# Eight-step graph ODE layer with layer norm, as binomial matrix powers

A Trainium2 kernel in raw Bass, and a series of changes to it. Each change is traced through the code, then its result is given.

The kernel handles samples of 512 nodes by 128 features in groups of GB = 4. Start-up builds the scaled adjacency L, its transposed powers LT, L2T and L3T, the weight powers R, the coefficient blocks C and a bias. Most operands are split into a float32r high part, made by the scalar engine, and a low part, made by the vector engine or GpSimd, and `product` issues three matmuls per pair. Per sample the vector engine normalises, and the tensor engine transposes into psT, forms two products in psZ and the coefficient products in the four banks of psW; per group `make_y1` and `make_y` reuse psW, and the results are added into xs and stored. The order comes from named semaphores, waited at fixed counts or at counts computed from the tile, sample or group index.

## The inputs

The reference program's inputs, by name, type and shape:

~~~text
x: float32 [16, 512, 128]
adj: float32 [512, 512]
L0_gnn_alpha_train: float32 [512]
L0_gnn_w: float32 [128, 128]
L0_gnn_d: float32 [128]
L0_gnn_fc_in_w: float32 [128, 128]
L0_gnn_fc_in_b: float32 [128]
~~~

## The kernel

This version passes the check below.

~~~python
from contextlib import ExitStack
from math import comb
import concourse.bass as bass
from concourse import mybir
ALU = mybir.AluOpType
ACT = mybir.ActivationFunctionType
AX = mybir.AxisListType
F32 = mybir.dt.float32
F32R = mybir.dt.float32r
P = 128
STEPS = 8
DT = 1.0 / STEPS
EPS = 1e-5
GB = 4
def build(nc, x, adj, alpha, w, d, fc_w, fc_b, out):
    B, N, D = x.shape
    T = N // P
    G = B // GB
    assert D == P and N == T * P and GB * D == 512 and N == 512 and B == G * GB
    place = {3 * (2 - c) + s: (s, c) for s in range(3) for c in range(3)}
    x_dram = x.rearrange("b (p t) d -> b p (t d)", t=T)
    out_dram = out.rearrange("(g b) (p t) d -> g t p b d", b=GB, t=T)
    adj_dram = adj.rearrange("(p t) m -> t p m", t=T)
    with ExitStack() as ctx:
        def sb(name, shape, dt=F32):
            return ctx.enter_context(nc.sbuf_tensor(name, shape, dt))
        def psum(name, shape):
            return ctx.enter_context(nc.psum_tensor(name, shape, F32))
        def sem(name):
            return ctx.enter_context(nc.semaphore(name))
        def pair(name, shape):
            return sb(name + "_hi", shape, F32R), sb(name + "_lo", shape, F32R)
        xs = sb("xs", [P, B, T, D])
        ident = sb("ident", [P, P])
        dt_ident = sb("dt_ident", [P, P])
        ones, unused = sb("ones", [P, 1]), sb("unused", [P, 2])
        sel = sb("sel", [P, 4])
        adj_sb = sb("adj_sb", [P, T, N])
        alpha_sb = sb("alpha_sb", [P, T])
        exp_alpha = sb("exp_alpha", [P, T])
        gate = sb("gate", [P, T])
        diag = sb("diag", [P, T])
        L = sb("L", [P, T, T, P])
        L_hi, L_lo = pair("L", [P, T, T, P])
        LT_hi, LT_lo = pair("LT", [P, T, N])
        L2T_hi, L2T_lo = pair("L2T", [P, T, N])
        L3T_hi, L3T_lo = pair("L3T", [P, T, N])
        w_sb = sb("w_sb", [P, P])
        d_sb = sb("d_sb", [P, 1])
        d_clip = sb("d_clip", [P, 1])
        wT = sb("wT", [P, P])
        wTd = sb("wTd", [P, P])
        fc_sb = sb("fc_sb", [P, P])
        b_sb = sb("b_sb", [P, 1])
        R = sb("R", [P, STEPS + 1, P])
        C = sb("C", [P, 3, 3 * P])
        C_hi, C_lo = pair("C", [P, 3, 3 * P])
        u_col = sb("u_col", [P, T, 3])
        u_split = sb("u_split", [P, T, P], F32R)
        u_rows = sb("u_rows", [P, N])
        g_col = sb("g_col", [P, P])
        g_rows = sb("g_rows", [P, P])
        bias = sb("bias", [P, T * D])
        stats = sb("stats", [P, T, 6])
        halves, halves_apart, apart_sq = sb("halves", [P, T, 2]), sb("halves_apart", [P, T]), sb("apart_sq", [P, T])
        mean = sb("mean", [P, T])
        var_eps, std, rstd0, newton, rstd = (sb(n, [P, T]) for n in ("var_eps", "std", "rstd0", "newton", "rstd"))
        normed = [sb(f"normed{n}", [P, T, D]) for n in range(2)]
        x0 = [pair(f"x0_{n}", [P, T, D]) for n in range(2)]
        srcT = [[pair(f"src{s}T_{n}", [P, N]) for s in range(3)] for n in range(2)]
        q2_hi, q2_lo = pair("q2", [P, T, GB, D])
        r1 = adj_sb[:].rearrange("p t (b d) -> p t b d", b=GB)
        y1_sum = [sb(f"y1_sum{n}", [P, GB * D]) for n in range(2)]
        y1_hi, y1_lo = (a[:].rearrange("p t c q -> p t (c q)") for a in (L_hi, L_lo))
        psW = psum("psW", [P, T, 512])
        psZ = psum("psZ", [P, 2, 512])
        psT = psum("psT", [P, 512])
        psS = psum("psS", [P, 512])
        adj_in = [sem(f"adj_in{t}") for t in range(T)]
        alpha_in, w_in, d_in, fc_in, b_in = (sem(n) for n in ("alpha_in", "w_in", "d_in", "fc_in", "b_in"))
        x_in = [sem(f"x_in{j}") for j in range(GB)]
        zeros_set, ident_set, sel_set, dt_ident_set = (sem(n) for n in ("zeros_set", "ident_set", "sel_set", "dt_ident_set"))
        ones_set, u_zero = sem("ones_set"), sem("u_zero")
        exp_set, gate_chain, gate_set = sem("exp_set"), sem("gate_chain"), sem("gate_set")
        L_scaled, L_set, L_hi_set, L_lo_set = sem("L_scaled"), sem("L_set"), sem("L_hi_set"), sem("L_lo_set")
        LT_done, LT_hi_set, LT_lo_set = sem("LT_done"), sem("LT_hi_set"), sem("LT_lo_set")
        L2T_done, L2T_hi_set, L2T_lo_set = sem("L2T_done"), sem("L2T_hi_set"), sem("L2T_lo_set")
        L3T_done, L3T_hi_set, L3T_lo_set = sem("L3T_done"), sem("L3T_hi_set"), sem("L3T_lo_set")
        d_set, wT_done, wTd_set = sem("d_set"), sem("wT_done"), sem("wTd_set")
        R_done, R_set = sem("R_done"), sem("R_set")
        FR_done, FR_set, C_sum, C_hi_set, C_lo_set = sem("FR_done"), sem("FR_set"), sem("C_sum"), sem("C_hi_set"), sem("C_lo_set")
        g_done, g_set, g_rows_done, g_rows_set = sem("g_done"), sem("g_set"), sem("g_rows_done"), sem("g_rows_set")
        u_chain, u_split_set, u_rows_done, u_rows_set = sem("u_chain"), sem("u_split_set"), sem("u_rows_done"), sem("u_rows_set")
        u_cols_done, bias_done, bias_set = sem("u_cols_done"), sem("bias_done"), sem("bias_set")
        ln_chain, std_set, normed_set, x0_hi_set, x0_lo_set = sem("ln_chain"), sem("std_set"), sem("normed_set"), sem("x0_hi_set"), sem("x0_lo_set")
        xT_done, xT_hi_set, xT_lo_set = sem("xT_done"), sem("xT_hi_set"), sem("xT_lo_set")
        z_done, z_hi_set, z_lo_set = sem("z_done"), sem("z_hi_set"), sem("z_lo_set")
        c_done, q2_lo_set, c_hi_set, c_lo_set, bias_added = sem("c_done"), sem("q2_lo_set"), sem("c_hi_set"), sem("c_lo_set"), sem("bias_added")
        y1_done, y1_sum_set, y1_hi_set, y1_lo_set = sem("y1_done"), sem("y1_sum_set"), sem("y1_hi_set"), sem("y1_lo_set")
        y_done, y_set, stored = sem("y_done"), sem("y_set"), sem("stored")
        LN = 9
        LN_VAR = 5
        block = ctx.enter_context(nc.Block())
        @block.sync
        def _(sp):
            sp.dma_start(alpha_sb[:], alpha.rearrange("(p t) -> p t", t=T)).then_inc(alpha_in, 16)
            sp.dma_start(adj_sb[:, 0, :], adj_dram[0]).then_inc(adj_in[0], 16)
            sp.dma_start(w_sb[:], w).then_inc(w_in, 16)
            sp.dma_start(adj_sb[:, 1, :], adj_dram[1]).then_inc(adj_in[1], 16)
            sp.dma_start(d_sb[:], d.rearrange("(p o) -> p o", o=1)).then_inc(d_in, 16)
            for t in range(2, T):
                sp.dma_start(adj_sb[:, t, :], adj_dram[t]).then_inc(adj_in[t], 16)
            for j in range(GB):
                sp.dma_start(xs[:, j, :, :], x_dram[j]).then_inc(x_in[j], 16)
            with sp.Fori(1, G) as g:
                for j in range(GB):
                    sp.wait_ge(x_in[j], 16 * g)
                    sp.dma_start(xs[:, bass.ds(GB * g + j, 1), :, :],
                                 x_dram[bass.ds(GB * g + j, 1)].rearrange("o p n -> (o p) n")).then_inc(x_in[j], 16)
            with sp.Fori(0, G) as g:
                for t in range(T):
                    sp.wait_ge(y_set, T * g + t + 1)
                    sp.dma_start(out_dram[bass.ds(g, 1), t].rearrange("o p b d -> (o p) b d"),
                                 xs[:, bass.ds(GB * g, GB), t, :]).then_inc(stored, 16)
            sp.wait_ge(stored, 16 * G * T)
        @block.gpsimd
        def _(pool):
            nc.gpsimd.memset(ident[:], 0.0).then_inc(zeros_set, 1)
            nc.gpsimd.memset(sel[:], 0.0).then_inc(zeros_set, 1)
            pool.wait_ge(zeros_set, 2)
            nc.gpsimd.affine_select(out=ident[:], in_=ident[:], compare_op=ALU.not_equal, fill=1.0, base=0,
                                    pattern=[[-1, P]], channel_multiplier=1).then_inc(ident_set, 1)
            for o in (0, 3):
                if o:
                    pool.wait_ge(sel_set, 1)
                nc.gpsimd.affine_select(out=sel[:], in_=sel[:], compare_op=ALU.not_equal, fill=1.0, base=-32 - o,
                                        pattern=[[-1, 4]], channel_multiplier=1).then_inc(sel_set, 1)
            pool.wait_ge(ident_set, 1)
            nc.gpsimd.tensor_scalar(dt_ident[:], ident[:], DT, 0.0, ALU.mult, ALU.add).then_inc(dt_ident_set, 1)
            for t in range(T):
                pool.wait_ge(L_hi_set, t + 1)
                nc.gpsimd.tensor_tensor(L_lo[:, t], L[:, t], L_hi[:, t].bitcast(F32), ALU.subtract).then_inc(L_lo_set, 1)
            def group(g):
                for j in range(GB):
                    pool.wait_ge(c_lo_set, 2 * (GB * g + j) + 2)
                    xb = xs[:, bass.ds(GB * g + j, 1), :, :].rearrange("p o t d -> p (o t d)")
                    nc.gpsimd.tensor_tensor(xb, xb, bias[:], ALU.add).then_inc(bias_added, 1)
            pool.wait_ge(bias_set, 1)
            with pool.Fori(0, G) as g:
                group(g)
        @block.scalar
        def _(act):
            act.wait_ge(ones_set, 1)
            nc.scalar.activation(unused[:, 0:1], ones[:], ACT.Exp)
            act.dma_start(fc_sb[:], fc_w).then_inc(fc_in, 16)
            act.dma_start(b_sb[:], fc_b.rearrange("(p o) -> p o", o=1)).then_inc(b_in, 16)
            act.wait_ge(alpha_in, 16)
            nc.scalar.activation(exp_alpha[:], alpha_sb[:], ACT.Exp, scale=-1.0).then_inc(exp_set, 1)
            nc.scalar.activation(unused[:, 1:2], ones[:], ACT.Sqrt)
            def power_of_r(n, lo, hi):
                act.wait_ge(R_done, n)
                nc.scalar.activation(R[:, lo:hi, :], psS[:, 0:(hi - lo) * P], ACT.Copy).then_inc(R_set, 1)
            def split_L(t):
                act.wait_ge(L_set, t + 1)
                nc.scalar.activation(L_hi[:, t], L[:, t], ACT.Copy).then_inc(L_hi_set, 1)
            def power_hi(done, count, hi, hi_set, t):
                act.wait_ge(done, count)
                nc.scalar.activation(hi[:, t, :], psW[:, t, :], ACT.Copy).then_inc(hi_set, 1)
            def fr_scaled(n):
                act.wait_ge(FR_done, n + 1)
                for j in range(3 * n, 3 * n + 3):
                    s, c = place[8 - j]
                    ins = nc.scalar.activation(C[:, s, c * P:(c + 1) * P], psS[:, (j - 3 * n) * P:(j - 3 * n + 1) * P],
                                               ACT.Copy, scale=float(comb(8, j)))
                ins.then_inc(FR_set, 1)
            def deviation(i):
                act.wait_ge(ln_chain, LN * i + LN_VAR)
                nc.scalar.activation(std[:], var_eps[:], ACT.Sqrt).then_inc(std_set, 1)
            def x0_hi(i, n):
                act.wait_ge(normed_set, i + 1)
                if not (isinstance(i, int) and i < 2):
                    act.wait_ge(z_done, 2 * i - 2)
                nc.scalar.activation(x0[n][0][:], normed[n][:], ACT.Relu).then_inc(x0_hi_set, 1)
            def xT_hi(i, n):
                act.wait_ge(xT_done, i + 1)
                nc.scalar.activation(srcT[n][0][0][:], psT[:], ACT.Relu).then_inc(xT_hi_set, 1)
            def z_hi(i, n, s):
                act.wait_ge(z_done, 2 * i + s)
                nc.scalar.activation(srcT[n][s][0][:], psZ[:, s - 1, :], ACT.Copy).then_inc(z_hi_set, 1)
            def c_hi(i, j):
                for h in range(2):
                    act.wait_ge(c_done, 2 * i + h + 1)
                    nc.scalar.activation(q2_hi[:, 2 * h:2 * h + 2, j, :], psW[:, 2 * h:2 * h + 2, 0:P], ACT.Copy)
                    nc.scalar.activation(r1[:, 2 * h:2 * h + 2, j, :], psW[:, 2 * h:2 * h + 2, P:2 * P],
                                         ACT.Copy).then_inc(c_hi_set, 1)
            def y1_hi_part(g):
                for t in range(T):
                    act.wait_ge(y1_sum_set, T * g + t + 1)
                    nc.scalar.activation(y1_hi[:, t], y1_sum[t % 2][:], ACT.Copy).then_inc(y1_hi_set, 1)
            def group(g, last=False):
                xT_hi(GB * g + 2, 0)
                z_hi(GB * g + 2, 0, 1)
                z_hi(GB * g + 2, 0, 2)
                c_hi(GB * g + 1, 1)
                xT_hi(GB * g + 3, 1)
                z_hi(GB * g + 3, 1, 1)
                z_hi(GB * g + 3, 1, 2)
                if not last:
                    deviation(GB * g + 4)
                c_hi(GB * g + 2, 2)
                if not last:
                    x0_hi(GB * g + 4, 0)
                    deviation(GB * g + 5)
                c_hi(GB * g + 3, 3)
                if not last:
                    x0_hi(GB * g + 5, 1)
                    deviation(GB * g + 6)
                    xT_hi(GB * g + 4, 0)
                    z_hi(GB * g + 4, 0, 1)
                    z_hi(GB * g + 4, 0, 2)
                    x0_hi(GB * g + 6, 0)
                    deviation(GB * g + 7)
                y1_hi_part(g)
                if not last:
                    xT_hi(GB * g + 5, 1)
                    z_hi(GB * g + 5, 1, 1)
                    z_hi(GB * g + 5, 1, 2)
                    x0_hi(GB * g + 7, 1)
                    c_hi(GB * g + 4, 0)
            split_L(0)
            power_of_r(1, 1, 2)
            split_L(1)
            split_L(2)
            power_of_r(2, 2, 3)
            split_L(3)
            for t in range(T):
                power_hi(LT_done, 1, LT_hi, LT_hi_set, t)
            power_of_r(3, 3, 5)
            deviation(0)
            x0_hi(0, 0)
            power_hi(L2T_done, 1, L2T_hi, L2T_hi_set, 0)
            power_of_r(4, 5, 9)
            power_hi(L2T_done, 2, L2T_hi, L2T_hi_set, 1)
            fr_scaled(0)
            deviation(1)
            x0_hi(1, 1)
            power_hi(L2T_done, 3, L2T_hi, L2T_hi_set, 2)
            fr_scaled(1)
            power_hi(L2T_done, 4, L2T_hi, L2T_hi_set, 3)
            fr_scaled(2)
            xT_hi(0, 0)
            z_hi(0, 0, 1)
            for t in range(T):
                power_hi(L3T_done, t + 1, L3T_hi, L3T_hi_set, t)
                if t == 2:
                    act.wait_ge(C_sum, STEPS)
                    nc.scalar.activation(C_hi[:], C[:], ACT.Copy).then_inc(C_hi_set, 1)
            deviation(2)
            z_hi(0, 0, 2)
            x0_hi(2, 0)
            xT_hi(1, 1)
            z_hi(1, 1, 1)
            z_hi(1, 1, 2)
            deviation(3)
            x0_hi(3, 1)
            c_hi(0, 0)
            with act.Fori(0, G - 1) as g:
                group(g)
            group(G - 1, last=True)
        @block.tensor
        def _(pe):
            def product(o, a, b, start, stop):
                nc.tensor.matmul(o, a[0], b[0], start=start, stop=False)
                nc.tensor.matmul(o, a[0], b[1], start=False, stop=False)
                return nc.tensor.matmul(o, a[1], b[0], start=False, stop=stop)
            def power_tile(b_hi, b_lo, t):
                for k in range(T):
                    ins = product(psW[:, t, :], (L_hi[:, k, t, :], L_lo[:, k, t, :]), (b_hi[:, k, :], b_lo[:, k, :]),
                                  k == 0, k == T - 1)
                return ins
            def transpose_x(i, n):
                pe.wait_ge(normed_set, i + 1)
                if not (isinstance(i, int) and i < 1):
                    pe.wait_ge(xT_lo_set, i)
                for t in range(T):
                    ins = nc.tensor.transpose(psT[:, t * P:(t + 1) * P], normed[n][:, t, :], ident[:])
                ins.then_inc(xT_done, 1)
            def make_z(i, n, s):
                if s == 1:
                    pe.wait_ge(x0_lo_set, i + 1)
                if not (isinstance(i, int) and i < 1):
                    pe.wait_ge(z_lo_set, 2 * i - 2 + s)
                lsT_hi, lsT_lo = (LT_hi, LT_lo) if s == 1 else (L2T_hi, L2T_lo)
                for m in range(T):
                    ins = product(psZ[:, s - 1, :], (x0[n][0][:, m, :], x0[n][1][:, m, :]),
                                  (lsT_hi[:, m, :], lsT_lo[:, m, :]), m == 0, m == T - 1)
                ins.then_inc(z_done, 1)
            def make_c(i, j, n):
                pe.wait_ge(xT_lo_set, i + 1)
                pe.wait_ge(z_lo_set, 2 * i + 2)
                for t in range(T):
                    if t % 2 == 0 and j > 0:
                        pe.wait_ge(c_lo_set, 2 * i - 1 + t // 2)
                    if t % 2 == 0 and j == 0 and not (isinstance(i, int) and i == 0):
                        pe.wait_ge(y_set, i - 2 + t)
                    nodes = slice(t * P, (t + 1) * P)
                    for s in range(3):
                        ins = product(psW[:, t, 0:3 * P], (srcT[n][s][0][:, nodes], srcT[n][s][1][:, nodes]),
                                      (C_hi[:, s, :], C_lo[:, s, :]), s == 0, s == 2)
                    if t % 2 == 1:
                        ins.then_inc(c_done, 1)
            def make_y1(g):
                for t in range(T):
                    if t % 2 == 0:
                        pe.wait_ge(c_lo_set, 2 * GB * g + 2 * GB - 1 + t // 2)
                    nodes = slice(t * P, (t + 1) * P)
                    for m in range(T):
                        if t == 0 and m % 2 == 0:
                            pe.wait_ge(q2_lo_set, 2 * GB * g + 2 * GB - 1 + m // 2)
                        ins = product(psW[:, t, :], (L3T_hi[:, m, nodes], L3T_lo[:, m, nodes]),
                                      (q2_hi[:, m], q2_lo[:, m]), m == 0, m == T - 1)
                    ins.then_inc(y1_done, 1)
            def make_y(g):
                for t in range(T):
                    nodes = slice(t * P, (t + 1) * P)
                    for m in range(T):
                        if t == 0:
                            pe.wait_ge(y1_lo_set, T * g + m + 1)
                        ins = product(psW[:, t, :], (L3T_hi[:, m, nodes], L3T_lo[:, m, nodes]),
                                      (y1_hi[:, m], y1_lo[:, m]), m == 0, m == T - 1)
                    ins.then_inc(y_done, 1)
            def group(g, last=False):
                transpose_x(GB * g + 2, 0)
                make_z(GB * g + 2, 0, 1)
                make_z(GB * g + 2, 0, 2)
                make_c(GB * g + 1, 1, 1)
                transpose_x(GB * g + 3, 1)
                make_z(GB * g + 3, 1, 1)
                make_z(GB * g + 3, 1, 2)
                make_c(GB * g + 2, 2, 0)
                make_c(GB * g + 3, 3, 1)
                if not last:
                    transpose_x(GB * g + 4, 0)
                    make_z(GB * g + 4, 0, 1)
                    make_z(GB * g + 4, 0, 2)
                make_y1(g)
                if not last:
                    transpose_x(GB * g + 5, 1)
                    make_z(GB * g + 5, 1, 1)
                    make_z(GB * g + 5, 1, 2)
                make_y(g)
                if not last:
                    make_c(GB * g + 4, 0, 0)
            def u_times(b_hi, b_lo):
                for n, (b, m) in enumerate([(b, m) for b in (b_hi, b_lo) for m in range(T)]):
                    ins = nc.tensor.matmul(psS[:], u_split[:, m, :], b[:, m, :], start=(n == 0), stop=(n == 2 * T - 1))
                ins.then_inc(u_rows_done, 1)
            def u_columns():
                for t in range(T):
                    ins = nc.tensor.matmul(psS[:, 4 * t:4 * t + 4], u_rows[:, t * P:(t + 1) * P], sel[:],
                                           start=True, stop=True)
                ins.then_inc(u_cols_done, 1)
            def power_of_r(n, by, lo, hi):
                pe.wait_ge(R_set, n)
                nc.tensor.matmul(psS[:, 0:(hi - lo) * P], R[:, by, :], R[:, lo:hi, :], start=True,
                                 stop=True).then_inc(R_done, 1)
            def transpose_l(t):
                pe.wait_ge(L_set, t + 1)
                for m in range(T):
                    ins = nc.tensor.transpose(psW[:, m, t * P:(t + 1) * P], L[:, t, m, :], ident[:])
                if t == T - 1:
                    ins.then_inc(LT_done, 1)
            pe.wait_ge(ident_set, 1)
            pe.wait_ge(w_in, 16)
            nc.tensor.transpose(psS[:, 0:P], w_sb[:], ident[:]).then_inc(wT_done, 1)
            transpose_l(0)
            pe.wait_ge(wTd_set, 1)
            nc.tensor.matmul(psS[:, 0:P], wTd[:], wT[:], start=True, stop=True).then_inc(R_done, 1)
            transpose_l(1)
            transpose_l(2)
            power_of_r(1, 1, 1, 2)
            transpose_l(3)
            power_of_r(2, 2, 1, 3)
            pe.wait_ge(L_lo_set, T)
            pe.wait_ge(LT_lo_set, T)
            power_tile(LT_hi, LT_lo, 0).then_inc(L2T_done, 1)
            power_of_r(3, 4, 1, 5)
            power_tile(LT_hi, LT_lo, 1).then_inc(L2T_done, 1)
            pe.wait_ge(fc_in, 16)
            pe.wait_ge(R_set, 4)
            nc.tensor.matmul(psS[:, 0:P], fc_sb[:], ident[:], start=True, stop=True)
            nc.tensor.matmul(psS[:, P:3 * P], fc_sb[:], R[:, 1:3, :], start=True, stop=True).then_inc(FR_done, 1)
            for n in (1, 2):
                power_tile(LT_hi, LT_lo, n + 1).then_inc(L2T_done, 1)
                pe.wait_ge(FR_set, n)
                nc.tensor.matmul(psS[:, 0:3 * P], fc_sb[:], R[:, 3 * n:3 * n + 3, :], start=True,
                                 stop=True).then_inc(FR_done, 1)
            transpose_x(0, 0)
            make_z(0, 0, 1)
            pe.wait_ge(FR_set, 3)
            pe.wait_ge(b_in, 16)
            for j in range(1, STEPS + 1):
                ins = nc.tensor.matmul(psS[:, j:j + 1], R[:, j, :], b_sb[:], start=True, stop=True)
            ins.then_inc(g_done, 1)
            pe.wait_ge(L2T_lo_set, T)
            power_tile(L2T_hi, L2T_lo, 0).then_inc(L3T_done, 1)
            pe.wait_ge(g_set, 1)
            pe.wait_ge(u_split_set, 1)
            u_times(LT_hi, LT_lo)
            power_tile(L2T_hi, L2T_lo, 1).then_inc(L3T_done, 1)
            pe.wait_ge(u_rows_set, 1)
            nc.tensor.transpose(psS[:, 0:P], g_col[:], ident[:]).then_inc(g_rows_done, 1)
            power_tile(L2T_hi, L2T_lo, 2).then_inc(L3T_done, 1)
            pe.wait_ge(g_rows_set, 1)
            pe.wait_ge(sel_set, 2)
            u_columns()
            power_tile(L2T_hi, L2T_lo, 3).then_inc(L3T_done, 1)
            pe.wait_ge(u_split_set, 2)
            for t in range(T):
                ins = nc.tensor.transpose(psS[:, t * P:(t + 1) * P], u_split[:, t, :].bitcast(F32), ident[:])
            ins.then_inc(u_rows_done, 1)
            make_z(0, 0, 2)
            pe.wait_ge(u_rows_set, 2)
            pe.wait_ge(L3T_lo_set, T)
            u_times(L3T_hi, L3T_lo)
            transpose_x(1, 1)
            make_z(1, 1, 1)
            pe.wait_ge(u_rows_set, 3)
            u_columns()
            make_z(1, 1, 2)
            pe.wait_ge(u_split_set, 3)
            u_times(L3T_hi, L3T_lo)
            pe.wait_ge(C_lo_set, 1)
            make_c(0, 0, 0)
            pe.wait_ge(u_rows_set, 4)
            for t in range(T):
                ins = nc.tensor.matmul(psS[:, t * P:(t + 1) * P], u_rows[:, t * P:(t + 1) * P], g_rows[:],
                                       start=True, stop=True)
            ins.then_inc(bias_done, 1)
            with pe.Fori(0, G - 1) as g:
                group(g)
            group(G - 1, last=True)
        @block.vector
        def _(dve):
            def lo_part(lo, full, hi):
                return nc.vector.tensor_tensor(lo, full, hi.bitcast(F32), ALU.subtract)
            def power_lo(hi_set, hi, lo, lo_set, t):
                dve.wait_ge(hi_set, t + 1)
                lo_part(lo[:, t, :], psW[:, t, :], hi[:, t, :]).then_inc(lo_set, 1)
            def statistics(i, j, g):
                dve.wait_ge(x_in[j], 16 * g + 16)
                xb = xs[:, bass.ds(i, 1), :, :]
                for t in range(T):
                    ins = nc.vector.bn_stats(stats[:, t, :], xb[:, :, t, :].rearrange("p o d -> p (o d)"))
                ins.then_inc(ln_chain, 1)
                dve.wait_ge(ln_chain, LN * i + 1)
                nc.vector.tensor_tensor(halves[:], stats[:, :, 1:3], stats[:, :, 4:6], ALU.add)
                nc.vector.tensor_tensor(halves_apart[:], stats[:, :, 1], stats[:, :, 4],
                                        ALU.subtract).then_inc(ln_chain, 1)
                dve.wait_ge(ln_chain, LN * i + 2)
                nc.vector.tensor_scalar(mean[:], halves[:, :, 0], 0.5, None, ALU.mult)
                nc.vector.tensor_tensor(apart_sq[:], halves_apart[:], halves_apart[:], ALU.mult).then_inc(ln_chain, 1)
                dve.wait_ge(ln_chain, LN * i + 3)
                nc.vector.scalar_tensor_tensor(apart_sq[:], apart_sq[:], D / 4.0, halves[:, :, 1], ALU.mult,
                                               ALU.add).then_inc(ln_chain, 1)
                dve.wait_ge(ln_chain, LN * i + 4)
                nc.vector.tensor_scalar(var_eps[:], apart_sq[:], 1.0 / D, EPS, ALU.mult, ALU.add).then_inc(ln_chain, 1)
            def normalize(i, n):
                dve.wait_ge(std_set, i + 1)
                nc.vector.reciprocal(rstd0[:], std[:]).then_inc(ln_chain, 1)
                dve.wait_ge(ln_chain, LN * i + 6)
                nc.vector.tensor_tensor(newton[:], var_eps[:], rstd0[:], ALU.mult).then_inc(ln_chain, 1)
                dve.wait_ge(ln_chain, LN * i + 7)
                nc.vector.scalar_tensor_tensor(newton[:], newton[:], -0.5, rstd0[:], ALU.mult, ALU.mult).then_inc(ln_chain, 1)
                dve.wait_ge(ln_chain, LN * i + 8)
                nc.vector.scalar_tensor_tensor(rstd[:], newton[:], 1.5, rstd0[:], ALU.add, ALU.mult).then_inc(ln_chain, 1)
                dve.wait_ge(ln_chain, LN * i + 9)
                xb = xs[:, bass.ds(i, 1), :, :]
                if not (isinstance(i, int) and i < 2):
                    dve.wait_ge(xT_done, i - 1)
                    dve.wait_ge(x0_hi_set, i - 1)
                for t in range(T):
                    ins = nc.vector.tensor_scalar(normed[n][:, t, :], xb[:, :, t, :].rearrange("p o d -> p (o d)"),
                                                  mean[:, t:t + 1], rstd[:, t:t + 1], ALU.subtract, ALU.mult)
                ins.then_inc(normed_set, 1)
            def relu_lo(lo, full, hi):
                return nc.vector.scalar_tensor_tensor(lo, full, 0.0, hi.bitcast(F32), ALU.max, ALU.subtract)
            def x0_lo(i, n):
                dve.wait_ge(x0_hi_set, i + 1)
                relu_lo(x0[n][1][:], normed[n][:], x0[n][0][:]).then_inc(x0_lo_set, 1)
            def xT_lo(i, n):
                dve.wait_ge(xT_hi_set, i + 1)
                relu_lo(srcT[n][0][1][:], psT[:], srcT[n][0][0][:]).then_inc(xT_lo_set, 1)
            def z_lo(i, n, s):
                dve.wait_ge(z_hi_set, 2 * i + s)
                lo_part(srcT[n][s][1][:], psZ[:, s - 1, :], srcT[n][s][0][:]).then_inc(z_lo_set, 1)
            def c_lo(i, j):
                for h in range(2):
                    dve.wait_ge(c_hi_set, 2 * i + h + 1)
                    t2 = slice(2 * h, 2 * h + 2)
                    lo_part(q2_lo[:, t2, j, :], psW[:, t2, 0:P], q2_hi[:, t2, j, :]).then_inc(q2_lo_set, 1)
                    xb = xs[:, bass.ds(i, 1), t2, :].rearrange("p o t d -> p (o t) d")
                    nc.vector.tensor_tensor(xb, psW[:, t2, 2 * P:3 * P], xb, ALU.add).then_inc(c_lo_set, 1)
            def y1_lo_tile(g, t):
                dve.wait_ge(y1_hi_set, T * g + t + 1)
                lo_part(y1_lo[:, t], y1_sum[t % 2][:], y1_hi[:, t]).then_inc(y1_lo_set, 1)
            def y1_part(g):
                for t in range(T):
                    dve.wait_ge(y1_done, T * g + t + 1)
                    if t >= 2:
                        dve.wait_ge(y1_lo_set, T * g + t - 1)
                    nc.vector.tensor_tensor(y1_sum[t % 2][:], psW[:, t, :], r1[:, t].rearrange("p b d -> p (b d)"),
                                            ALU.add).then_inc(y1_sum_set, 1)
                    if t:
                        y1_lo_tile(g, t - 1)
                y1_lo_tile(g, T - 1)
            def y_part(g):
                dve.wait_ge(bias_added, GB * g + GB)
                for t in range(T):
                    dve.wait_ge(y_done, T * g + t + 1)
                    xg = xs[:, bass.ds(GB * g, GB), t, :]
                    nc.vector.tensor_tensor(xg, psW[:, t, :].rearrange("p (b d) -> p b d", b=GB), xg,
                                            ALU.add).then_inc(y_set, 1)
            def group(g, last=False):
                xT_lo(GB * g + 2, 0)
                z_lo(GB * g + 2, 0, 1)
                z_lo(GB * g + 2, 0, 2)
                c_lo(GB * g + 1, 1)
                xT_lo(GB * g + 3, 1)
                z_lo(GB * g + 3, 1, 1)
                z_lo(GB * g + 3, 1, 2)
                if not last:
                    statistics(GB * g + 4, 0, g + 1)
                c_lo(GB * g + 2, 2)
                if not last:
                    normalize(GB * g + 4, 0)
                    statistics(GB * g + 5, 1, g + 1)
                    x0_lo(GB * g + 4, 0)
                c_lo(GB * g + 3, 3)
                if not last:
                    normalize(GB * g + 5, 1)
                    statistics(GB * g + 6, 2, g + 1)
                    x0_lo(GB * g + 5, 1)
                    xT_lo(GB * g + 4, 0)
                    z_lo(GB * g + 4, 0, 1)
                    z_lo(GB * g + 4, 0, 2)
                    normalize(GB * g + 6, 0)
                    statistics(GB * g + 7, 3, g + 1)
                    x0_lo(GB * g + 6, 0)
                y1_part(g)
                if not last:
                    xT_lo(GB * g + 5, 1)
                    z_lo(GB * g + 5, 1, 1)
                    z_lo(GB * g + 5, 1, 2)
                    normalize(GB * g + 7, 1)
                    x0_lo(GB * g + 7, 1)
                y_part(g)
                if not last:
                    c_lo(GB * g + 4, 0)
            def split_u(n, block_u):
                dve.wait_ge(u_chain, n)
                o = 32 * block_u
                nc.vector.tensor_copy(u_split[:, :, o:o + 3], u_col[:]).then_inc(u_chain, 1)
                dve.wait_ge(u_chain, n + 1)
                lo_part(u_split[:, :, o + 3:o + 6], u_col[:], u_split[:, :, o:o + 3]).then_inc(u_split_set, 1)
            def keep_u_rows(done, block_to, block_from):
                dve.wait_ge(u_rows_done, done)
                to, fr = 32 * block_to, 32 * block_from
                nc.vector.tensor_copy(u_rows[to:to + 6, :], psS[fr:fr + 6, :]).then_inc(u_rows_set, 1)
            def make_l(t):
                dve.wait_ge(adj_in[t], 16)
                nc.vector.tensor_scalar(L[:, t], adj_sb[:, t, :].rearrange("p (q c) -> p c q", c=T), gate[:, t:t + 1],
                                        None, ALU.mult).then_inc(L_scaled, 1)
                dve.wait_ge(L_scaled, t + 1)
                nc.vector.scalar_tensor_tensor(L[:, t, t, :], ident[:], diag[:, t:t + 1], L[:, t, t, :], ALU.mult,
                                               ALU.add).then_inc(L_set, 1)
            def polynomial(i):
                if i:
                    dve.wait_ge(C_sum, i)
                for k in range(STEPS - i):
                    s, c = place[k]
                    block_k = C[:, s, c * P:(c + 1) * P]
                    ins = nc.vector.scalar_tensor_tensor(block_k, R[:, i, :] if i else dt_ident[:],
                                                         DT * comb(k + i, k) if i else 1.0, block_k,
                                                         ALU.mult, ALU.add)
                ins.then_inc(C_sum, 1)
            nc.vector.memset(ones[:], 1.0).then_inc(ones_set, 1)
            nc.vector.memset(u_split[:].bitcast(F32), 0.0).then_inc(u_zero, 1)
            nc.vector.memset(u_rows[:], 0.0).then_inc(u_zero, 1)
            nc.vector.memset(g_col[:], 0.0).then_inc(u_zero, 1)
            nc.vector.memset(u_col[:], 1.0).then_inc(u_chain, 1)
            dve.wait_ge(exp_set, 1)
            nc.vector.tensor_scalar(exp_alpha[:], exp_alpha[:], 1.0, None, ALU.add).then_inc(gate_chain, 1)
            dve.wait_ge(gate_chain, 1)
            nc.vector.reciprocal(gate[:], exp_alpha[:]).then_inc(gate_chain, 1)
            dve.wait_ge(gate_chain, 2)
            nc.vector.tensor_scalar(gate[:], gate[:], DT * 0.5, None, ALU.mult).then_inc(gate_chain, 1)
            dve.wait_ge(gate_chain, 3)
            nc.vector.tensor_scalar(diag[:], gate[:], -1.0, 1.0 - DT, ALU.mult, ALU.add).then_inc(gate_set, 1)
            dve.wait_ge(gate_set, 1)
            dve.wait_ge(ident_set, 1)
            make_l(0)
            dve.wait_ge(d_in, 16)
            nc.vector.tensor_scalar(d_clip[:], d_sb[:], 0.0, 1.0, ALU.max, ALU.min).then_inc(d_set, 1)
            dve.wait_ge(wT_done, 1)
            nc.vector.tensor_copy(wT[:], psS[:, 0:P])
            dve.wait_ge(d_set, 1)
            nc.vector.tensor_scalar(wTd[:], psS[:, 0:P], d_clip[:, 0:1], DT, ALU.mult, ALU.mult).then_inc(wTd_set, 1)
            for t in range(1, T):
                make_l(t)
            statistics(0, 0, 0)
            for t in range(T):
                power_lo(LT_hi_set, LT_hi, LT_lo, LT_lo_set, t)
            normalize(0, 0)
            statistics(1, 1, 0)
            x0_lo(0, 0)
            dve.wait_ge(u_chain, 1)
            nc.vector.tensor_reduce(u_col[:, :, 1], L[:].rearrange("p t c q -> p t (c q)"), AX.X,
                                    ALU.add).then_inc(u_chain, 1)
            dve.wait_ge(u_zero, 3)
            split_u(2, 1)
            power_lo(L2T_hi_set, L2T_hi, L2T_lo, L2T_lo_set, 0)
            power_lo(L2T_hi_set, L2T_hi, L2T_lo, L2T_lo_set, 1)
            normalize(1, 1)
            statistics(2, 2, 0)
            power_lo(L2T_hi_set, L2T_hi, L2T_lo, L2T_lo_set, 2)
            x0_lo(1, 1)
            power_lo(L2T_hi_set, L2T_hi, L2T_lo, L2T_lo_set, 3)
            dve.wait_ge(FR_set, 3)
            dve.wait_ge(dt_ident_set, 1)
            polynomial(0)
            polynomial(1)
            dve.wait_ge(g_done, 1)
            dve.wait_ge(b_in, 16)
            for k in range(STEPS + 1):
                col = psS[:, STEPS - k:STEPS + 1 - k] if k < STEPS else b_sb[:]
                for o in (0, 3):
                    at = 32 * (k // 3) + k % 3 + o
                    ins = nc.vector.tensor_scalar(g_col[:, at:at + 1], col, float(comb(STEPS, k)), None, ALU.mult)
            ins.then_inc(g_set, 1)
            xT_lo(0, 0)
            z_lo(0, 0, 1)
            polynomial(2)
            power_lo(L3T_hi_set, L3T_hi, L3T_lo, L3T_lo_set, 0)
            keep_u_rows(1, 1, 1)
            polynomial(3)
            power_lo(L3T_hi_set, L3T_hi, L3T_lo, L3T_lo_set, 1)
            dve.wait_ge(g_rows_done, 1)
            nc.vector.tensor_copy(g_rows[:], psS[:, 0:P]).then_inc(g_rows_set, 1)
            polynomial(4)
            power_lo(L3T_hi_set, L3T_hi, L3T_lo, L3T_lo_set, 2)
            columns = psS[:, 0:4 * T].rearrange("p (t u) -> p t u", u=4)
            dve.wait_ge(u_cols_done, 1)
            nc.vector.tensor_copy(u_col[:, :, 2], columns[:, :, 1]).then_inc(u_chain, 1)
            split_u(4, 1)
            for i in range(5, STEPS):
                polynomial(i)
            power_lo(L3T_hi_set, L3T_hi, L3T_lo, L3T_lo_set, 3)
            keep_u_rows(2, 0, 1)
            normalize(2, 0)
            statistics(3, 3, 0)
            z_lo(0, 0, 2)
            x0_lo(2, 0)
            keep_u_rows(3, 1, 1)
            xT_lo(1, 1)
            z_lo(1, 1, 1)
            dve.wait_ge(u_cols_done, 2)
            nc.vector.tensor_copy(u_col[:], columns[:, :, 0:3]).then_inc(u_chain, 1)
            split_u(6, 2)
            z_lo(1, 1, 2)
            dve.wait_ge(C_hi_set, 1)
            lo_part(C_lo[:], C[:], C_hi[:]).then_inc(C_lo_set, 1)
            keep_u_rows(4, 2, 2)
            normalize(3, 1)
            x0_lo(3, 1)
            c_lo(0, 0)
            dve.wait_ge(bias_done, 1)
            nc.vector.tensor_copy(bias[:], psS[:]).then_inc(bias_set, 1)
            with dve.Fori(0, G - 1) as g:
                group(g)
            group(G - 1, last=True)
_INS = ["x", "adj", "L0_gnn_alpha_train", "L0_gnn_w", "L0_gnn_d", "L0_gnn_fc_in_w", "L0_gnn_fc_in_b"]
def kernel(**inputs):
    import numpy as np
    import concourse.bacc as bacc
    from concourse.bass_utils import run_bass_kernel_spmd
    nc = bacc.Bacc("TRN2", target_bir_lowering=False, num_devices=1)
    arrays, args = {}, []
    for name in _INS:
        a = np.ascontiguousarray(inputs[name])
        arrays[f"in_{name}"] = a
        args.append(nc.dram_tensor(f"in_{name}", a.shape, mybir.dt.from_np(a.dtype), kind="ExternalInput").ap())
    args.append(nc.dram_tensor("out_0", arrays["in_x"].shape, F32, kind="ExternalOutput").ap())
    build(nc, *args)
    r = run_bass_kernel_spmd(nc, [arrays], core_ids=[0])
    return r.results[0]["out_0"]
~~~

## The check

Each version is built for the chip and then run in the instruction-level simulator with its race detector on. The run must end, and the outputs must be finite and agree with the reference within bounds. A version can fail by a data race (a PSUM bank conflict among them), a semaphore race, a deadlock, NaN or inf, wrong values, a read of memory that it has not written, or a refusal by the build. The simulator fills memory that was never written with NaN and refuses most reads of bytes that still belong to an earlier tile.

## Change 1, to the kernel above

~~~diff
--- before.py
+++ after.py
@@ -98,6 +98,7 @@
         c_done, q2_lo_set, c_hi_set, c_lo_set, bias_added = sem("c_done"), sem("q2_lo_set"), sem("c_hi_set"), sem("c_lo_set"), sem("bias_added")
         y1_done, y1_sum_set, y1_hi_set, y1_lo_set = sem("y1_done"), sem("y1_sum_set"), sem("y1_hi_set"), sem("y1_lo_set")
         y_done, y_set, stored = sem("y_done"), sem("y_set"), sem("stored")
+        WARM_UP = 8
         LN = 9
         LN_VAR = 5
         block = ctx.enter_context(nc.Block())
@@ -257,9 +258,9 @@
                     nc.scalar.activation(C_hi[:], C[:], ACT.Copy).then_inc(C_hi_set, 1)
             deviation(2)
             z_hi(0, 0, 2)
-            x0_hi(2, 0)
             xT_hi(1, 1)
             z_hi(1, 1, 1)
+            x0_hi(2, 0)
             z_hi(1, 1, 2)
             deviation(3)
             x0_hi(3, 1)
@@ -311,12 +312,10 @@
                         ins.then_inc(c_done, 1)
             def make_y1(g):
                 for t in range(T):
-                    if t % 2 == 0:
-                        pe.wait_ge(c_lo_set, 2 * GB * g + 2 * GB - 1 + t // 2)
                     nodes = slice(t * P, (t + 1) * P)
                     for m in range(T):
                         if t == 0 and m % 2 == 0:
-                            pe.wait_ge(q2_lo_set, 2 * GB * g + 2 * GB - 1 + m // 2)
+                            pe.wait_ge(c_lo_set, 2 * GB * g + 2 * GB - 1 + m // 2)
                         ins = product(psW[:, t, :], (L3T_hi[:, m, nodes], L3T_lo[:, m, nodes]),
                                       (q2_hi[:, m], q2_lo[:, m]), m == 0, m == T - 1)
                     ins.then_inc(y1_done, 1)
@@ -371,6 +370,8 @@
                 if t == T - 1:
                     ins.then_inc(LT_done, 1)
             pe.wait_ge(ident_set, 1)
+            for _ in range(WARM_UP):
+                nc.tensor.matmul(psZ[:, 0, 0:P], ident[:], ident[:], start=True, stop=True)
             pe.wait_ge(w_in, 16)
             nc.tensor.transpose(psS[:, 0:P], w_sb[:], ident[:]).then_inc(wT_done, 1)
             transpose_l(0)
@@ -381,9 +382,12 @@
             power_of_r(1, 1, 1, 2)
             transpose_l(3)
             power_of_r(2, 2, 1, 3)
-            pe.wait_ge(L_lo_set, T)
-            pe.wait_ge(LT_lo_set, T)
-            power_tile(LT_hi, LT_lo, 0).then_inc(L2T_done, 1)
+            for k in range(T):
+                pe.wait_ge(L_lo_set, k + 1)
+                pe.wait_ge(LT_lo_set, k + 1)
+                ins = product(psW[:, 0, :], (L_hi[:, k, 0, :], L_lo[:, k, 0, :]), (LT_hi[:, k, :], LT_lo[:, k, :]),
+                              k == 0, k == T - 1)
+            ins.then_inc(L2T_done, 1)
             power_of_r(3, 4, 1, 5)
             power_tile(LT_hi, LT_lo, 1).then_inc(L2T_done, 1)
             pe.wait_ge(fc_in, 16)
@@ -657,19 +661,19 @@
                 polynomial(i)
             power_lo(L3T_hi_set, L3T_hi, L3T_lo, L3T_lo_set, 3)
             keep_u_rows(2, 0, 1)
-            normalize(2, 0)
-            statistics(3, 3, 0)
+            dve.wait_ge(C_hi_set, 1)
+            lo_part(C_lo[:], C[:], C_hi[:]).then_inc(C_lo_set, 1)
             z_lo(0, 0, 2)
-            x0_lo(2, 0)
             keep_u_rows(3, 1, 1)
             xT_lo(1, 1)
             z_lo(1, 1, 1)
             dve.wait_ge(u_cols_done, 2)
             nc.vector.tensor_copy(u_col[:], columns[:, :, 0:3]).then_inc(u_chain, 1)
             split_u(6, 2)
+            normalize(2, 0)
+            statistics(3, 3, 0)
             z_lo(1, 1, 2)
-            dve.wait_ge(C_hi_set, 1)
-            lo_part(C_lo[:], C[:], C_hi[:]).then_inc(C_lo_set, 1)
+            x0_lo(2, 0)
             keep_u_rows(4, 2, 2)
             normalize(3, 1)
             x0_lo(3, 1)
~~~

The change adds warm-up matmuls into psZ, reorders start-up steps around x0_hi(2, 0), normalize(2, 0) and C_lo, splits the first L2T tile's waits per k, and makes make_y1 wait on c_lo_set alone. Two things are to be checked: whether each c_lo_set count in make_y1 also covers the q2_lo half read next, and whether L_lo_set and LT_lo_set at k + 1 cover every access of step k.

For half h of sample i, `c_lo` issues the `q2_lo` subtraction and then the add into `xs`, whose `.then_inc(c_lo_set, 1)` brings the count to 2i + h + 1. Sample 4g + 3 gives 8g + 7 and 8g + 8, the values `make_y1` awaits at m = 0 and m = 2. The Trainium skill's PSUM page calls VectorE's queue strict FIFO and says an attached increment fires on completion, so each count covers the subtraction ahead of it, and `q2_hi` through the `c_hi_set` wait in `c_lo`. The last reads of psW tiles 0 and 1, then 2 and 3, fall under the same counts.

Step k reads tile k of `L_hi`, `L_lo`, `LT_hi` and `LT_lo`. GpSimd raises `L_lo_set` to k + 1 with tile k, after `L_hi_set`; `power_lo` raises `LT_lo_set` likewise, after `LT_hi_set`. The output is `psW[:, 0, :]` alone, whose last reader is `power_lo` at t = 0, covered by the first wait. Tile 1 is overwritten only after `LT_lo_set` reaches 4.

The reorder closes no cycle of waits. The lines that the vector engine now runs ahead of `normalize(2, 0)` need the scalar engine only up to `z_hi(1, 1, 1)`, which precedes `x0_hi(2, 0)`, and `C_hi_set` 1 is raised ahead of the `L3T_hi_set` 4 that `power_lo` has already awaited. The warm-up matmuls carry no increment, and `make_z(0, 0, 1)` opens with `start` true in the same bank, so it overwrites what they left.

Verdict: it passes the check.

Result: the version passed the check.

## Change 2, on top of change 1

~~~diff
--- before.py
+++ after.py
@@ -312,10 +312,12 @@
                         ins.then_inc(c_done, 1)
             def make_y1(g):
                 for t in range(T):
+                    if t % 2 == 0:
+                        pe.wait_ge(c_lo_set, 2 * GB * g + 2 * GB - 1 + t // 2)
                     nodes = slice(t * P, (t + 1) * P)
                     for m in range(T):
                         if t == 0 and m % 2 == 0:
-                            pe.wait_ge(c_lo_set, 2 * GB * g + 2 * GB - 1 + m // 2)
+                            pe.wait_ge(q2_lo_set, 2 * GB * g + 2 * GB - 1 + m // 2)
                         ins = product(psW[:, t, :], (L3T_hi[:, m, nodes], L3T_lo[:, m, nodes]),
                                       (q2_hi[:, m], q2_lo[:, m]), m == 0, m == T - 1)
                     ins.then_inc(y1_done, 1)
~~~

The change gives make_y1 a c_lo_set wait at every even t and turns its wait at t == 0 and even m from c_lo_set to q2_lo_set. Two things are to be checked: whether the c_lo_set count at each even t covers the last reads of psW tiles t and t + 1, and whether the q2_lo_set count covers q2_hi and q2_lo tiles m and m + 1.

Half h of sample 4g + 3 is the last user of psW tiles 2h and 2h + 1 before `make_y1`. The scalar engine copies columns 0:P and P:2P and raises `c_hi_set`; `c_lo` waits for that, reads columns 0:P, and then reads `psW[:, t2, 2 * P:3 * P]` in the add that raises `c_lo_set` to 8g + 7 + h. The wait at t = 0 asks 8g + 7 and precedes the writes to tiles 0 and 1. The wait at t = 2 asks 8g + 8 and precedes those to tiles 2 and 3.

The `q2_lo` subtraction raises `q2_lo_set` once per half, so sample 4g + 3 brings it to 8g + 7 and 8g + 8, with t2 holding two tiles each time. `make_y1` asks 8g + 7 before m = 0 and 8g + 8 before m = 2, so m = 1 and m = 3 need no further wait. That subtraction reads `q2_hi` only after `c_hi_set`, which covers the high part. `make_c(GB * g + 3, 3, 1)` precedes `make_y1(g)` on the tensor engine, so every count arrives.

Verdict: it passes the check.

Result: the version passed the check.

## Change 3, on top of change 2

~~~diff
--- before.py
+++ after.py
@@ -663,9 +663,10 @@
                 polynomial(i)
             power_lo(L3T_hi_set, L3T_hi, L3T_lo, L3T_lo_set, 3)
             keep_u_rows(2, 0, 1)
-            dve.wait_ge(C_hi_set, 1)
-            lo_part(C_lo[:], C[:], C_hi[:]).then_inc(C_lo_set, 1)
+            normalize(2, 0)
+            statistics(3, 3, 0)
             z_lo(0, 0, 2)
+            x0_lo(2, 0)
             keep_u_rows(3, 1, 1)
             xT_lo(1, 1)
             z_lo(1, 1, 1)
~~~

After keep_u_rows(2, 0, 1) on the vector engine, the change replaces the C_hi_set wait and the C_lo subtraction with normalize(2, 0) and statistics(3, 3, 0), and adds x0_lo(2, 0) after z_lo(0, 0, 2). Two things are to be checked: whether C_lo is written and C_lo_set raised before make_c(0, 0, 0), and whether ln_chain, normed_set and x0_lo_set advance once per sample.

`lo_part(C_lo[:], C[:], C_hi[:]).then_inc(C_lo_set, 1)` is the line taken out, so `C_lo_set` stays at 0 and `pe.wait_ge(C_lo_set, 1)` before `make_c(0, 0, 0)` cannot pass. That is a second fault, met later: up to its `split_u(6, 2)` the highest counts that the vector engine needs from the tensor engine, directly or through the scalar engine's lines up to `x0_hi(2, 0)`, are `xT_done` 2, `z_done` 3, `u_rows_done` 3 and `u_cols_done` 2, all raised ahead of that wait.

The version it starts from already has `normalize(2, 0)` and `statistics(3, 3, 0)` after `split_u(6, 2)`, so both now run twice. `statistics(2, 2, 0)` leaves `ln_chain` at 23, the first `normalize(2, 0)` takes it to 27, and `statistics(3, 3, 0)` to 32. In the second `normalize(2, 0)` the reciprocal into `rstd0` is due to raise it to 33, but `dve.wait_ge(ln_chain, LN * i + 6)` asks only 24, met long before. The multiply into `newton` then reads `rstd0` with nothing ordering it behind that write. The Trainium skill's VectorE page says the DRAIN does not make a same-engine read-after-write safe, so a chip can read it stale too.

Verdict: it fails with a data race.

Result: the version failed with a data race.

~~~text
RaceCondition: Single-core race (core 0)
READ(rstd0) without proper synchronization with prior op WRITE(rstd0) which is DVE instruction #172, but this READ is only synchronized with DVE instructions through #170.
Prior Instruction I-1911 : DVE Reciprocal wait:S[std_set]>=3 out=[dt.float32@rstd0_set:[[4, 128], [1, 4]]] in=[dt.float32@std_set:[[4, 128], [1, 4]]]  update:S[ln_chain]++1
Current Instruction I-1913 : DVE TensorTensor wait:S[ln_chain]>=24 out=[dt.float32@newton_set:[[4, 128], [1, 4]]] in=[dt.float32@var_eps_set:[[4, 128], [1, 4]], dt.float32@rstd0_set:[[4, 128], [1, 4]]] op=AluOpType.mult  update:S[ln_chain]++1
~~~

## Change 4, on top of change 2

~~~diff
--- before.py
+++ after.py
@@ -146,15 +146,21 @@
                     pool.wait_ge(c_lo_set, 2 * (GB * g + j) + 2)
                     xb = xs[:, bass.ds(GB * g + j, 1), :, :].rearrange("p o t d -> p (o t d)")
                     nc.gpsimd.tensor_tensor(xb, xb, bias[:], ALU.add).then_inc(bias_added, 1)
+                for t in range(T):
+                    pool.wait_ge(y1_hi_set, T * g + t + 1)
+                    nc.gpsimd.tensor_tensor(y1_lo[:, t], y1_sum[t % 2][:], y1_hi[:, t].bitcast(F32),
+                                            ALU.subtract).then_inc(y1_lo_set, 1)
             pool.wait_ge(bias_set, 1)
             with pool.Fori(0, G) as g:
                 group(g)
         @block.scalar
         def _(act):
+            act.dma_start(w_sb[:], w).then_inc(w_in, 16)
+            act.dma_start(d_sb[:], d.rearrange("(p o) -> p o", o=1)).then_inc(d_in, 16)
+            act.dma_start(fc_sb[:], fc_w).then_inc(fc_in, 16)
+            act.dma_start(b_sb[:], fc_b.rearrange("(p o) -> p o", o=1)).then_inc(b_in, 16)
             act.wait_ge(ones_set, 1)
             nc.scalar.activation(unused[:, 0:1], ones[:], ACT.Exp)
-            act.dma_start(fc_sb[:], fc_w).then_inc(fc_in, 16)
-            act.dma_start(b_sb[:], fc_b.rearrange("(p o) -> p o", o=1)).then_inc(b_in, 16)
             act.wait_ge(alpha_in, 16)
             nc.scalar.activation(exp_alpha[:], alpha_sb[:], ACT.Exp, scale=-1.0).then_inc(exp_set, 1)
             nc.scalar.activation(unused[:, 1:2], ones[:], ACT.Sqrt)
~~~

The change adds a y1_lo subtraction loop to the gpsimd group, and puts DMAs of w_sb and d_sb, with those of fc_sb and b_sb moved up, at the head of the scalar program. Two things are to be checked: whether each y1_lo tile has one writer and one y1_lo_set count, and whether w_in and d_in at 16 mean that all writes to w_sb and d_sb have landed.

`y1_lo_tile` on the vector engine writes `y1_lo[:, t]` and raises `y1_lo_set` for all four t, and the new GpSimd loop does both again. The tiles then have two unordered writers and 8 counts per group where `make_y` reckons with T = 4. This is a second fault, but it lies behind `pool.wait_ge(bias_set, 1)` and the group's work, so start-up comes first.

`sp.dma_start(w_sb[:], w).then_inc(w_in, 16)` remains third in the sync program, and `act.dma_start(w_sb[:], w).then_inc(w_in, 16)` now heads the scalar program; `d_sb` is doubled in the same way. Neither `w_sb` DMA stands behind a wait, so two queues write the same 128 partitions of `w_sb` with no semaphore between them: a write-write race.

The bytes are equal, yet a chip is not safe either. The Trainium skill's DMA page says a 128-partition DMA runs on 16 engines and each of them posts its own +1, so `pe.wait_ge(w_in, 16)` can be met by eight engines of each DMA while the rest of `w_sb` has not landed.

Verdict: it fails with a data race.

Result: the version failed with a data race.

~~~text
RaceCondition: Single-core race (core 0)
WRITE(w_sb) without proper synchronization with prior op WRITE(w_sb) that updates w_in to 16, but this WRITE only waited on w_in >= 0. Both are SDMA packets (numbered per (queue, engine) ring, over the whole run, in the order their producers registered them): prior is packets on HWDGE queue of Activation (qActDynamicHW) engines 0,1,2,3,4,5,6,7,8,9,10,11,12,13,14,15 (#0 on engine 0); current is packets on HWDGE queue of SP (qSPDynamicHW) engines 0,1,2,3,4,5,6,7,8,9,10,11,12,13,14,15 (#2 on engine 0): different DMA queues, and nothing but a waited semaphore orders packets across queues. Remedy:  [cut]
[cut]
~~~

## Change 5, to the kernel above

~~~diff
--- before.py
+++ after.py
@@ -98,6 +98,7 @@
         c_done, q2_lo_set, c_hi_set, c_lo_set, bias_added = sem("c_done"), sem("q2_lo_set"), sem("c_hi_set"), sem("c_lo_set"), sem("bias_added")
         y1_done, y1_sum_set, y1_hi_set, y1_lo_set = sem("y1_done"), sem("y1_sum_set"), sem("y1_hi_set"), sem("y1_lo_set")
         y_done, y_set, stored = sem("y_done"), sem("y_set"), sem("stored")
+        WARM_UP = 8
         LN = 9
         LN_VAR = 5
         block = ctx.enter_context(nc.Block())
@@ -257,9 +258,9 @@
                     nc.scalar.activation(C_hi[:], C[:], ACT.Copy).then_inc(C_hi_set, 1)
             deviation(2)
             z_hi(0, 0, 2)
-            x0_hi(2, 0)
             xT_hi(1, 1)
             z_hi(1, 1, 1)
+            x0_hi(2, 0)
             z_hi(1, 1, 2)
             deviation(3)
             x0_hi(3, 1)
@@ -371,6 +372,8 @@
                 if t == T - 1:
                     ins.then_inc(LT_done, 1)
             pe.wait_ge(ident_set, 1)
+            for _ in range(WARM_UP):
+                nc.tensor.matmul(psZ[:, 0, 0:P], ident[:], ident[:], start=True, stop=True)
             pe.wait_ge(w_in, 16)
             nc.tensor.transpose(psS[:, 0:P], w_sb[:], ident[:]).then_inc(wT_done, 1)
             transpose_l(0)
@@ -657,19 +660,19 @@
                 polynomial(i)
             power_lo(L3T_hi_set, L3T_hi, L3T_lo, L3T_lo_set, 3)
             keep_u_rows(2, 0, 1)
-            normalize(2, 0)
-            statistics(3, 3, 0)
+            dve.wait_ge(C_hi_set, 1)
+            lo_part(C_lo[:], C[:], C_hi[:]).then_inc(C_lo_set, 1)
             z_lo(0, 0, 2)
-            x0_lo(2, 0)
             keep_u_rows(3, 1, 1)
             xT_lo(1, 1)
             z_lo(1, 1, 1)
             dve.wait_ge(u_cols_done, 2)
             nc.vector.tensor_copy(u_col[:], columns[:, :, 0:3]).then_inc(u_chain, 1)
             split_u(6, 2)
+            normalize(2, 0)
+            statistics(3, 3, 0)
             z_lo(1, 1, 2)
-            dve.wait_ge(C_hi_set, 1)
-            lo_part(C_lo[:], C[:], C_hi[:]).then_inc(C_lo_set, 1)
+            x0_lo(2, 0)
             keep_u_rows(4, 2, 2)
             normalize(3, 1)
             x0_lo(3, 1)
~~~

The change adds warm-up matmuls into psZ, moves x0_hi(2, 0) behind z_hi(1, 1, 1), and on the vector engine computes C_lo earlier and normalize(2, 0), statistics(3, 3, 0) and x0_lo(2, 0) later. Two things are to be checked: whether the reordered waits among the vector, scalar and tensor engines form no cycle, and whether make_z(0, 0, 1) overwrites what the warm-up left in psZ.

By its `C_lo` line the vector engine has issued all eight `polynomial` calls and passed `power_lo` on L3T tile 3, whose `L3T_hi_set` 4 the scalar engine raises after `C_hi_set`; that wait is already met. `normalize(2, 0)` needs `std_set` 3 from `deviation(2)`, which needs `ln_chain` 23 from the earlier `statistics(2, 2, 0)`. Between the two the vector engine needs the scalar engine only up to `z_hi(1, 1, 1)`, ahead of `x0_hi(2, 0)`. The tensor engine's `make_z(1, 1, 1)` needs `x0_lo_set` 2 and `z_lo_set` 1, and the following `u_columns` needs `u_rows_set` 3, all from earlier vector lines. `x0_hi(2, 0)` then finds `normed_set` 3, and `z_lo(1, 1, 2)` and `x0_lo(2, 0)` come after that `normalize`. No circle closes.

The eight warm-up matmuls follow `pe.wait_ge(ident_set, 1)` and write `psZ[:, 0, 0:P]`. `make_z(0, 0, 1)` writes all 512 columns on the same engine, where matmuls complete in program order, and opens with `start` true at m == 0, which overwrites. `z_hi(0, 0, 1)` reads after `z_done` 1.

Verdict: it passes the check.

Result: the version passed the check.
